# A change to a kernel

A Trainium2 kernel in raw Bass. Each change is traced through the code before it is run; then its result is given, and at the end why.

## The inputs

From the reference program:

~~~python
kernel_name = 'mk_macaron_d1_jaxref_r2_87d737'
~~~

The reference program's inputs, by name, type and shape:

~~~text
L0_attn_x: float32 [2, 4096, 512]
L0_attn_Wq: float32 [512, 512]
L0_attn_Wk: float32 [512, 512]
L0_attn_Wv: float32 [512, 512]
L0_attn_Wo: float32 [512, 512]
L0_attn_bo: float32 [512]
L0_ffn_attn_mask: bool [2048, 2048]
L0_ffn_Wg: float32 [512, 16]
L0_ffn_Wq: float32 [16, 512, 64]
L0_ffn_bq: float32 [16, 64]
L0_ffn_Wkv: float32 [16, 512, 128]
L0_ffn_bkv: float32 [16, 128]
L0_ffn_Wo: float32 [16, 64, 512]
L0_ffn_bo: float32 [512]
L0_ffn_ln_g: float32 [512]
L0_ffn_ln_b: float32 [512]
~~~

## The kernel

This version passes the check below. Parts that the changes do not touch are left out, as marked.

~~~python
from contextlib import ExitStack
import concourse.bass as bass
from concourse import mybir
P = 128
BATCH, LEN, E = 2, 4096, 512
H, D = 16, 32
QUADS = P // D
GROUPS = E // P
C = 128
CHUNKS = LEN // C
DA = D + 1
TOK = BATCH * C
# ... lines 13 to 15 left out
SUM_DOWN = 2.0 ** -27
# ... lines 17 to 19 left out
F16 = mybir.dt.float16
# ... lines 21 to 24 left out
HI, LO = 0, 1
PASSES = ((HI, HI), (HI, LO), (LO, HI))
K_STACK = (HI, HI, LO)
Q_STACK = (HI, LO, HI)
STACK = len(K_STACK) * D
RESTACKS = QUADS * len(K_STACK)
class Signal:
    def __init__(self, sem, per, by=1, base=0):
        self.sem, self.per, self.by, self.base = sem, per, by, base
    def at(self, i, k=0):
        return i * (self.per * self.by) + (self.base + self.by * (k + 1))
def wait(eng, signal, i, k=0):
    if isinstance(i, int) and i < 0:
        return
    eng.wait_ge(signal.sem, signal.at(i, k))
def build(nc, x, Wq, Wk, Wv, Wo, attn_bo, ln_g, ln_b, out):
    with ExitStack() as ctx:
        def sb(name, shape, dt=F32):
            return ctx.enter_context(nc.sbuf_tensor(name, shape, dt))
        def ps(name, shape=(P, E), dt=F32):
            return ctx.enter_context(nc.psum_tensor(name, list(shape), dt))
        def sem(name):
            return ctx.enter_context(nc.semaphore(name))
# ... lines 48 to 56 stand in the diff
        neg_half = sb("neg_half", [P, BATCH])
        half4 = sb("half4", [P, 4])
        wT = [sb(f"wT{m}", [P, 2, GROUPS, E], F16) for m in range(4)]
# ... lines 60 to 66 left out
        inv_scale = sb("inv_scale", [P, 2])
        f_bound = sb("f_bound", [P, 2])
        f_scale = sb("f_scale", [P, 2])
# ... lines 70 to 78 stand in the diff
        raw = sb("raw", [P, BATCH, 6])
        stat0 = sb("stat0", [P, BATCH, 2])
        stat1 = sb("stat1", [P, BATCH, 2])
        stat2 = sb("stat2", [P, BATCH, 2])
        var0 = sb("var0", [P, BATCH])
        var1 = sb("var1", [P, BATCH])
        var2 = sb("var2", [P, BATCH])
        rstd0 = sb("rstd0", [P, BATCH])
        rstd1 = sb("rstd1", [P, BATCH])
        rstd2 = sb("rstd2", [P, BATCH])
        minus_one = sb("minus_one", [P, BATCH])
        neg_mean = sb("neg_mean", [P, BATCH])
# ... lines 91 to 97 stand in the diff
        KS = [sb(f"KS{p}", [P, H, TOK], F16) for p in range(2)]
        KN = [sb(f"KN{p}", [P, BATCH, 2, E], F16) for p in range(2)]
        VN = [sb(f"VN{p}", [P, BATCH, 2, H, DA], F16) for p in range(2)]
        AM = sb("AM", [P, 4, E])
        A = sb("A", [P, BATCH, 2, GROUPS, E], F16)
        wnat = [A[:, m].rearrange("p f g q -> p (f g q)").bitcast(F32).rearrange("p (c e) -> p c e", c=GROUPS)
# ... lines 104 to 110 stand in the diff
        RDEN = sb("RDEN", [P, 2, H // 2])
        ATTN = sb("ATTN", [P, BATCH, E])
        AT = sb("AT", [P, BATCH, 2, E], F16)
        X2 = sb("X2", [P, BATCH, E])
        Y = sb("Y", [P, BATCH, E])
# ... lines 116 to 125 stand in the diff
        consts_done = sem("consts_done")
        pool_step = sem("pool_step")
# ... lines 128 to 145 left out
        x1bo_done = sig("x1bo_done", 1)
        g0_done, g2_done = sig("g0_done", 2), sig("g2_done", 2)
        x_gained, x1_done, xn_done = sig("x_gained", 2), sig("x1_done", 2), sig("xn_done", 2)
        xT_filled, xT_hi, xT_lo = sig("xT_filled", 2), sig("xT_hi", 2), sig("xT_lo", 2)
        q_filled, q_exp, q_relu = sig("q_filled", 2), sig("q_exp", 2), sig("q_relu", 2)
        q_phi, q_hi, q_lo = sig("q_phi", 2), sig("q_hi", 2), sig("q_lo", 2)
# ... lines 152 to 158 stand in the diff
        sc_copied, sc_cut = sig("sc_copied", 4), sig("sc_cut", 4)
# ... lines 160 to 167 stand in the diff
        y_stored = sig("y_stored", 1, 16)
        a_lo_even = sem("a_lo_even")
        last_var, last_rstd = sem("last_var"), sem("last_rstd")
# ... lines 171 to 177 stand in the diff
                self.t, self.r = t, r
                self.number = isinstance(t, int)
            def chunk(self, ahead):
                return self.t * 2 + (self.r + ahead)
            def parity(self, ahead):
                return (self.r + ahead) % 2
            def pair(self, ahead, by):
                return self.t * by + ((self.r + ahead) // 2 + 1) * by
            def has(self, ahead):
                return not self.number or 0 <= self.chunk(ahead) < steps
# ... lines 188 to 198 left out
        def pair_wait(eng, sems, st, ahead, by):
            eng.wait_ge(sems[st.parity(ahead)], st.pair(ahead, by))
        passed = {e: sem(f"passed_{e}") for e in ("sp", "pool", "dve")}
        def stand(eng, name):
            eng.sem_inc(passed[name], 1)
        block = ctx.enter_context(nc.Block())
        @block.sync
        def _(sp):
            def load_x(i):
                sp.dma_start(X[:, i], x[:, i * C:(i + 1) * C, :].rearrange("b p e -> p b e")).then_inc(x_loaded[i], 16)
            load_x(0)
            sp.dma_start(gain[:], ln_g.rearrange("(a n) -> a n", a=1).to_broadcast([P, E])).then_inc(norm_consts_loaded, 16)
            sp.dma_start(shift[:], ln_b.rearrange("(a n) -> a n", a=1).to_broadcast([P, E])).then_inc(norm_consts_loaded, 16)
            for m in W_ORDER:
                sp.dma_start(wnat[m], weights[m].rearrange("(c p) e -> p c e", p=P)).then_inc(w_loaded[m], 16)
            sp.dma_start(obias[:], attn_bo.rearrange("(a n) -> a n", a=1).to_broadcast([P, E])).then_inc(obias_loaded, 16)
            load_x(1)
            def body(st):
                n, p = st.chunk(1), st.parity(1)
                if st.has(4) and (not st.number or st.chunk(4) >= 2):
                    wait(sp, x_gained, st.chunk(2), 1)
                    stand(sp, "sp")
                    i = st.chunk(4)
                    start = i * C
                    sp.dma_start(X[:, st.parity(4)], x[:, bass.ds(start, C), :].rearrange("b p e -> p b e")).then_inc(x_loaded[st.parity(4)], 16)
# ... lines 224 to 235 stand in the diff
                                         KT[D * h:D * h + D, half]).then_inc(k_stacked[p], 16)
                if st.has(-1):
                    i = st.chunk(-1)
                    wait(sp, y_done, i, 1)
                    stand(sp, "sp")
                    sp.dma_start(out[:, bass.ds(i * C, C), :].rearrange("b p e -> p b e"), Y[:]).then_inc(y_stored.sem, 16)
                if st.has(0) and not st.has(1):
                    i = st.chunk(0)
                    for b in range(BATCH):
                        wait(sp, y_done, i, b)
                        sp.dma_start(out[b, i * C:(i + 1) * C, :], Y[:, b]).then_inc(y_stored.sem, 16)
            run_first(body)
            run(sp, body)
            sp.wait_ge(y_stored.sem, y_stored.at(steps - 2) + 16 * BATCH)
        @block.gpsimd
        def _(pool):
            g = nc.gpsimd
            count = [0]
            def link(ins):
                count[0] += 1
                ins.then_inc(pool_step, 1)
                pool.wait_ge(pool_step, count[0])
            g.memset(neg_half[:], -0.5)
            g.memset(half4[:], 0.5)
# ... lines 260 to 275 stand in the diff
                    wait(pool, rstd_done, prev)
                wait(pool, stat_done, i, 1)
                a, c = (1.0 + EPS, EPS * EPS) if double else (1.0, EPS)
                stand(pool, "pool")
                g.tensor_scalar(var[:], stat[:, :, 1], a, c, ALU.mult, ALU.add).then_inc(var_done.sem, 1)
                wait(pool, var_done, i)
                g.tensor_tensor(rstd_[:], var[:], neg_half[:], ALU.pow).then_inc(rstd_done.sem, 1)
            def norms(pair):
                at = slice(2 * pair, 2 * pair + 2)
                pool.wait_ge(norm2_done, pair + 1)
                g.partition_all_reduce(norm2_all[:, at], norm2[:, at], P, RMAX).then_inc(norm2_reduced, 1)
                pool.wait_ge(norm2_reduced, pair + 1)
                g.tensor_tensor(norm[:, at], norm2_all[:, at], half4[:, at], ALU.pow).then_inc(norm_done, 1)
            def body(st):
                s, n, f, back = st.chunk(0), st.chunk(1), st.chunk(2), st.chunk(-1)
                def x1_bias():
                    if not ATTEND:
                        pool.wait_ge(obias_loaded, 16)
                    wait(pool, x1_done, n, 1)
                    if st.has(-1):
                        wait(pool, x2_done, back, 1)
                    g.tensor_tensor(X1BO[:, st.parity(1)], X1[:],
                                    obias[:].unsqueeze(1).to_broadcast([P, BATCH, E]), ALU.add).then_inc(x1bo_done.sem, 1)
                def norm_offset():
# ... lines 300 to 303 left out
                    g.tensor_tensor(neg_mean[:], stat1[:, :, 0], minus_one[:], ALU.mult).then_inc(neg_mean_done.sem, 1)
                    wait(pool, neg_mean_done, f)
                    wait(pool, rstd1_done, f)
                    g.tensor_tensor(offset1[:], neg_mean[:], rstd1[:], ALU.mult).then_inc(offset1_done.sem, 1)
                def cut(b, hg):
# ... lines 309 to 312 left out
                    g.affine_select(out=am, in_=am, compare_op=ALU.is_ge, fill=0.0, base=0,
                                    pattern=[[0, QUADS], [1, C]], channel_multiplier=-1).then_inc(sc_cut.sem, 1)
                def split_a(b, hg):
                    k = b * GROUPS + hg
                    if not PROJECT and hg % 2 == 0:
                        return
# ... lines 319 to 330 stand in the diff
                def finish_last(b):
                    if b == 0:
                        wait(pool, y_done, back, 1)
                    wait(pool, stat2_done, s, b)
                    g.tensor_scalar(var2[:, b:b + 1], stat2[:, b, 1:2], 1.0 + EPS, EPS * EPS,
                                    ALU.mult, ALU.add).then_inc(last_var, 1)
# ... lines 337 to 339 left out
                def rstd0_of_x():
                    if PROJECT:
                        wait(pool, x1_done, n, 1)
# ... lines 343 to 350 left out
                PROJECT, ATTEND, FRONT, FINISH = st.has(1), st.has(0), st.has(2), st.has(-1)
# ... lines 352 to 383 left out
                if FRONT and not PROJECT:
                    norms(1)
                if ATTEND:
                    cut(1, 1)
                    split_a(1, 0)
                    split_a(1, 1)
# ... lines 390 to 400 stand in the diff
            run_first(body)
            run(pool, body)
        @block.scalar
        def _(act):
# ... lines 405 to 411 left out
            def w_half(j):
                m = W_ORDER[j]
                act.wait_ge(scales_done, j // 2 + 1)
                for c in range(GROUPS):
                    k = j * GROUPS + c
                    act.wait_ge(wT_filled, k + 1)
                    a.activation(wT[m][:, HI, c], W_BANKS[k][:], ACT.Copy, scale=w_scale[:, m:m + 1]).then_inc(wT_hi, 1)
            square(0)
            square(1)
            def body(st):
                s, n, f, back = st.chunk(0), st.chunk(1), st.chunk(2), st.chunk(-1)
                PROJECT, ATTEND, FRONT, FINISH = st.has(1), st.has(0), st.has(2), st.has(-1)
                def normalise(b):
# ... lines 425 to 427 left out
                    a.activation(XN[:, b], X1[:, b], ACT.Identity, bias=offset1[:, b:b + 1],
                                 scale=rstd1[:, b:b + 1]).then_inc(xn_done.sem, 1)
# ... lines 430 to 446 stand in the diff
                        wait(act, v_filled, n, 1)
                    a.activation(XT[:, HI, :, b * C:(b + 1) * C], TP[b][:].rearrange("p (c t) -> p c t", c=GROUPS),
                                 ACT.Copy, scale=X_UP).then_inc(xT_hi.sem, 1)
                def exp_relu_k(b):
# ... lines 451 to 472 stand in the diff
                    if FINISH:
                        wait(act, st_filled, back, 2 * b + 1)
                    a.activation(KN[st.parity(1)][:, b, HI], PHI[:, b], ACT.Copy, scale=f_scale[:, 1:2]).then_inc(k_hi.sem, 1)
                def copy_scores(b, hg):
                    k = b * GROUPS + hg
# ... lines 478 to 480 left out
                    elif FINISH:
                        wait(act, a_lo, back, k + 4)
                    a.activation(AM[:, k % 4], SC[hg % 2][:], ACT.Copy, scale=SUM_DOWN).then_inc(sc_copied.sem, 1)
                def split_a(b, hg):
                    k = b * GROUPS + hg
                    wait(act, sc_cut if hg % 2 else sc_masked, s, k // 2)
# ... lines 487 to 504 stand in the diff
                    if FINISH:
# ... lines 506 to 512 stand in the diff
                    act.wait_ge(consts_scaled, 2)
                    front_scale(0)
# ... lines 515 to 573 left out
                if FINISH:
                    back_scale(0, back)
                    back_scale(1, back)
                if PROJECT:
                    q_half(0)
# ... lines 579 to 594 stand in the diff
                    v_half(0)
                if ATTEND:
# ... lines 597 to 619 left out
        def _(dve):
            v = nc.vector
            count = [0]
            def link(ins):
                count[0] += 1
                ins.then_inc(dve_setup, 1)
                dve.wait_ge(dve_setup, count[0])
# ... lines 627 to 638 left out
            def row_sums(pair):
                at = slice(2 * pair, 2 * pair + 2)
# ... lines 641 to 643 left out
            def scales(pair):
                at = slice(2 * pair, 2 * pair + 2)
# ... lines 646 to 660 left out
            def w_low(j):
                m = W_ORDER[j]
                for c in range(GROUPS):
                    k = j * GROUPS + c
                    dve.wait_ge(wT_hi, k + 1)
                    v.scalar_tensor_tensor(wT[m][:, LO, c], W_BANKS[k][:], w_scale[:, m:m + 1], wT[m][:, HI, c],
                                           ALU.mult, ALU.subtract).then_inc(wT_lo, 1)
# ... lines 668 to 672 left out
            def body(st):
                s, n, f, back = st.chunk(0), st.chunk(1), st.chunk(2), st.chunk(-1)
                PROJECT, ATTEND, FRONT, FINISH = st.has(1), st.has(0), st.has(2), st.has(-1)
                def front_stats(b):
                    if b == 0:
                        pair_wait(dve, x_loaded, st, 2, 16)
                        if st.has(1):
                            wait(dve, var0_done, n)
                            wait(dve, x1_done, n, 1)
                            wait(dve, stat1_done, n, 1)
                    stats(X[:, st.parity(2), b], raw, stat0, stat0_raw, stat0_done, f, b)
# ... lines 684 to 694 stand in the diff
                    if b == 0:
# ... lines 696 to 702 stand in the diff
                    if b == 0 and st.has(1):
                        wait(dve, var1_done, n)
                    stats(X1[:, b], raw, stat1, stat1_raw, stat1_done, f, b)
                def x_low(b):
                    wait(dve, xT_hi, f, b)
                    v.scalar_tensor_tensor(XT[:, LO, :, b * C:(b + 1) * C],
                                           TP[b][:].rearrange("p (c t) -> p c t", c=GROUPS), X_UP,
                                           XT[:, HI, :, b * C:(b + 1) * C],
                                           ALU.mult, ALU.subtract).then_inc(xT_lo.sem, 1)
                def mask(b, hg):
# ... lines 713 to 720 left out
                    v.tensor_tensor(AM[:, k % 4].rearrange("p (h q) -> p h q", h=QUADS),
                                    SC[hg % 2][:].rearrange("p (h q) -> p h q", h=QUADS),
                                    causal[:].unsqueeze(1).to_broadcast([P, QUADS, C]),
                                    ALU.mult).then_inc(sc_masked.sem, 1)
                def split_a(b, hg):
                    k = b * GROUPS + hg
                    wait(dve, a_hi, s, k)
# ... lines 728 to 744 stand in the diff
                    v.scalar_tensor_tensor(KN[st.parity(1)][:, b, LO], PHI[:, b], f_scale[:, 1:2],
# ... lines 746 to 752 stand in the diff
                    k = 2 * b + hf
                    wait(dve, av_filled, s, k)
                    av = AV[hf][:, 0:2 * QUADS * DA].rearrange("p (h d) -> p h d", d=DA)
                    if b == 1:
                        wait(dve, attn_done, s, hf)
                    elif FINISH:
                        wait(dve, attn_done, back, 2 + hf)
                    v.tensor_scalar(DEN[:, hf], av[:, :, D], den_eps[:], None, ALU.add).then_inc(den_done.sem, 1)
                    wait(dve, den_done, s, k)
                    v.reciprocal(RDEN[:, hf], DEN[:, hf]).then_inc(rden_done.sem, 1)
                    wait(dve, rden_done, s, k)
                    if FINISH and hf == 0:
                        wait(dve, attnT_filled, back, b)
# ... lines 766 to 782 stand in the diff
                                           ALU.mult, ALU.subtract).then_inc(attnT_lo.sem, 1)
                def add_out(b):
                    wait(dve, out_filled, s, b)
                    if b == 0:
                        wait(dve, x1bo_done, s)
# ... lines 788 to 807 stand in the diff
                    if last:
                        wait(dve, y_stored, back)
# ... lines 810 to 816 stand in the diff
                    front_stats(1)
                if FRONT and not PROJECT:
# ... lines 819 to 828 left out
                    x_low(1)
                    row_sums(1)
                    w_low(1)
                    scales(1)
                    return
                if ATTEND and not PROJECT:
                    back_gain(0, back)
                    back_gain(1, back)
                    mask(0, 0)
                    mask(0, 2)
                    split_a(0, 0)
                    mask(1, 0)
                    split_a(0, 2)
                    mask(1, 2)
                    quotient(0, 0)
                    split_a(1, 0)
                    quotient(0, 1)
                    split_a(1, 2)
                    quotient(1, 0)
                    quotient(1, 1)
                    attn_low(0)
                    back_y(0, back)
                    back_y(1, back)
                    attn_low(1)
                    add_out(0)
                    back_gain(0, s, True)
                    add_out(1)
                    back_gain(1, s, True)
                    back_y(0, s, True)
                    back_y(1, s, True)
# ... lines 859 to 891 left out
                    low_q(0)
                if ATTEND:
# ... lines 894 to 927 stand in the diff
                if FRONT:
                    x_low(1)
# ... lines 930 to 934 left out
        def _(pe):
            t_ = nc.tensor
            pe.wait_ge(consts_done, 1)
            pe.wait_ge(zeroed, 1)
            def w_transposes(first, last):
                for k in range(first, last):
                    m, c = W_ORDER[k // GROUPS], k % GROUPS
                    pe.wait_ge(w_loaded[m], 16)
                    if k >= W_REUSE:
                        pe.wait_ge(wT_lo, k - len(SC + AV) + 1)
                    for o in range(GROUPS):
                        ins = t_.transpose(W_BANKS[k][:, o * P:(o + 1) * P],
                                           wnat[m][:, o, c * P:(c + 1) * P], ident[:])
                    ins.then_inc(wT_filled, 1)
# ... lines 949 to 968 stand in the diff
                        for c, w, m in todo:
                            ins = t_.matmul(PJ[pr][:, g * TOK:(g + 1) * TOK], wT[0][:, w, c, fb * P:(fb + 1) * P],
                                            XT[:, m, c, :], start=(c, w, m) == todo[0], stop=(c, w, m) == todo[-1])
                    ins.then_inc(q_filled.sem, 1)
                def project_k(b):
                    if not ATTEND:
                        pe.wait_ge(wT_lo, GROUPS)
                    wait(pe, xT_lo, n, b)
                    if FINISH:
                        wait(pe, x2_done, back, b)
                    elif ATTEND:
                        wait(pe, v_lo, s, b)
                    project(1, b, k_filled)
# ... lines 982 to 1003 stand in the diff
                        pair_wait(pe, q_stacked, st, 0, 16 * RESTACKS)
                        pair_wait(pe, k_stacked, st, 0, 16 * RESTACKS)
                    reader = sc_copied if hg % 2 else sc_masked
# ... lines 1007 to 1010 left out
                    for h in range(QUADS):
                        head = hg * QUADS + h
                        ins = t_.matmul(SC[hg % 2][:, h * C:(h + 1) * C], KS[cur][0:STACK, head, b * C:(b + 1) * C],
                                        QS[cur][0:STACK, head, b * C:(b + 1) * C], start=True, stop=True)
                    ins.then_inc(sc_filled.sem, 1)
                def attend(b, hf):
                    wait(pe, a_lo, s, b * GROUPS + 2 * hf + 1)
                    if not PROJECT:
                        pe.wait_ge(a_lo_even, 2 * b + hf + 1)
                    if FINISH and hf == 0:
                        wait(pe, s_lo, back, b)
                    if b == 1:
                        wait(pe, attn_done, s, hf)
                    elif FINISH:
                        wait(pe, attn_done, back, 2 + hf)
                    for g in range(2):
                        hg = 2 * hf + g
                        w_ = QUADS * DA
# ... lines 1029 to 1031 left out
                        for h in range(QUADS):
                            for w, m in PASSES:
                                ins = t_.matmul(AV[hf][:, g * w_ + h * DA:g * w_ + (h + 1) * DA],
                                                A[:, b, w, hg, h * C:(h + 1) * C], VN[cur][:, b, m, hg * QUADS + h, :],
                                                start=False, stop=(h == QUADS - 1 and (w, m) == PASSES[-1]))
                    ins.then_inc(av_filled.sem, 1)
# ... lines 1038 to 1071 stand in the diff
                    w_transposes(0, W_REUSE)
                    x_transposes(0)
# ... lines 1074 to 1109 left out
                if ATTEND:
                    scores(0, 2)
# ... lines 1112 to 1120 stand in the diff
                    scores(1, 0)
                    attend(0, 0)
# ... lines 1123 to 1169 left out
~~~

## The check

Each version is built for the chip and then run in the instruction-level simulator with its race detector on. The run must end, and the outputs must be finite and agree with the reference within bounds. A version can fail by a data race, a semaphore race, a deadlock, NaN or inf, wrong values, a read of memory that it has not written, or a refusal by the build. The simulator fills memory that was never written with NaN and refuses most reads of bytes that still belong to an earlier tile. The race detector takes semaphore waits and drains, with what follows from them, as order. Queue order serves between TensorE's matmuls and transposes, except in the row-tile case below; on another engine it does not order a compute instruction's write after an earlier compute instruction's read, whatever the distance. It also counts as data races, when nothing orders them, two engines on one PSUM bank and 32-partition quadrant, reads included; two matmuls from different row tiles of one tiling mode into one bank and quadrant; and two Pool instructions in which different Q7 cores both read or both write the same 16 partitions, the cores being counted from each operand's start partition. A wait on an engine's compute instruction covers its earlier compute instructions. Most reads of SBUF or PSUM bytes last written under another tensor's name are refused, padding included.

## Change 1, to the kernel above

~~~diff
--- before.py
+++ after.py
@@ -48,9 +48,8 @@
         def sig(name, per, by=1, base=0):
             return Signal(sem(name), per, by, base)
         ident = sb("ident", [P, P])
-        ident16 = sb("ident16", [P, P], F16)
         causal = sb("causal", [P, P])
-        blocks = sb("blocks", [P, QUADS, DA])
+        diag = sb("diag", [P, QUADS])
         gain = sb("gain", [P, E])
         shift = sb("shift", [P, E])
         obias = sb("obias", [P, E])
@@ -70,9 +69,6 @@
         den_eps = sb("den_eps", [P, 1])
         out_scale = sb("out_scale", [P, 1])
         X = sb("X", [P, 2, BATCH, E])
-        G0 = sb("G0", [P, BATCH, E])
-        G2 = sb("G2", [P, BATCH, E])
-        GAINED = sb("GAINED", [P, BATCH, E])
         X1 = sb("X1", [P, BATCH, E])
         X1BO = sb("X1BO", [P, 2, BATCH, E])
         XN = sb("XN", [P, BATCH, E])
@@ -91,7 +87,6 @@
         offset1 = sb("offset1", [P, BATCH])
         XT = sb("XT", [P, 2, GROUPS, TOK], F16)
         PHI = sb("PHI", [P, 4, E])
-        RELU = sb("RELU", [P, 2, E])
         QT = [sb(f"QT{p}", [P, 2, GROUPS, TOK], F16) for p in range(2)]
         KT = sb("KT", [P, 2, GROUPS, TOK], F16)
         QS = [sb(f"QS{p}", [P, H, TOK], F16) for p in range(2)]
@@ -104,7 +99,6 @@
                 for m in range(2)]
         wnat += [QS[m][:].rearrange("p h t -> p (h t)").bitcast(F32).rearrange("p (c e) -> p c e", c=GROUPS)
                  for m in range(2)]
-        DELTA = sb("DELTA", [P, 2, 2 * QUADS * DA])
         S = sb("S", [P, BATCH, 2, 2 * QUADS * DA])
         SH = sb("SH", [P, BATCH, 2, 2, 2 * QUADS * DA], F16)
         DEN = sb("DEN", [P, 2, H // 2])
@@ -116,10 +110,10 @@
         raw2 = sb("raw2", [P, BATCH, 6])
         wsq = Y[:, 0]
         TP = [ps(f"TP{i}") for i in range(2)]
-        PJ = [ps(f"PJ{i}") for i in range(2)]
+        PJ2 = ps("PJ", (P, 2, E))
+        PJ = [PJ2[:, i] for i in range(2)]
         SC = [ps(f"SC{i}") for i in range(2)]
         AV = [ps(f"AV{i}") for i in range(2)]
-        TP16 = [t[:].bitcast(F16) for t in TP]
         w_loaded = [sem(f"w_loaded{m}") for m in range(4)]
         norm_consts_loaded = sem("norm_consts_loaded")
         obias_loaded = sem("obias_loaded")
@@ -152,7 +146,7 @@
         k_filled, k_exp, k_relu = sig("k_filled", 2), sig("k_exp", 2), sig("k_relu", 2)
         k_phi, k_hi, k_lo = sig("k_phi", 2), sig("k_hi", 2), sig("k_lo", 2)
         v_filled, v_hi, v_lo = sig("v_filled", 2), sig("v_hi", 2), sig("v_lo", 2)
-        kT_filled, kT_copied = sig("kT_filled", 2), sig("kT_copied", 2)
+        k_turned = sig("k_turned", BATCH, 16)
         q_stacked = [sem(f"q_stacked{p}") for p in range(2)]
         k_stacked = [sem(f"k_stacked{p}") for p in range(2)]
         sc_filled, sc_masked = sig("sc_filled", 8), sig("sc_masked", 4)
@@ -160,8 +154,8 @@
         a_hi, a_lo = sig("a_hi", 8), sig("a_lo", 8)
         av_filled, den_done, rden_done, attn_done = (sig("av_filled", 4), sig("den_done", 4),
                                                      sig("rden_done", 4), sig("attn_done", 4))
-        st_filled, delta_done = sig("st_filled", 4), sig("delta_done", 4)
-        s_added, s_hi, s_lo = sig("s_added", 4), sig("s_hi", 2), sig("s_lo", 2)
+        st_filled = sig("st_filled", 4)
+        s_added, s_hi, s_lo = sig("s_added", 2), sig("s_hi", 2), sig("s_lo", 2)
         attnT_filled, attnT_hi, attnT_lo = sig("attnT_filled", 2), sig("attnT_hi", 2), sig("attnT_lo", 2)
         out_filled, x2_done = sig("out_filled", 2), sig("x2_done", 2)
         x2_gained, y_done = sig("x2_gained", 2), sig("y_done", 2)
@@ -171,7 +165,7 @@
         steps = CHUNKS
         weights = (Wq, Wk, Wv, Wo)
         W_ORDER = (1, 0, 2, 3)
-        W_BANKS = PJ + (SC + AV) * 3 + SC
+        W_BANKS = [PJ2[:, i] for i in range(2)] + (SC + AV) * 3 + SC
         W_REUSE = len(PJ + SC + AV)
         class Step:
             def __init__(self, t, r):
@@ -224,12 +218,22 @@
                 if st.has(1):
                     if st.has(-1):
                         wait(sp, sc_filled, st.chunk(-1), 7)
+                        stand(sp, "sp")
+                    if st.has(0):
+                        pair_wait(sp, k_stacked, st, 0, 16 * RESTACKS)
+                        stand(sp, "sp")
+                    for b in range(BATCH):
+                        wait(sp, k_lo, n, b)
+                        stand(sp, "sp")
+                        sp.dma_start_transpose(KT[:, :, :, b * C:(b + 1) * C].rearrange("p f c t -> p (f c) t"),
+                                               KN[p][:, b].rearrange("p f e -> p (f e)")).then_inc(k_turned.sem, 16)
                     for half, j in sorted((half, j) for j, half in enumerate(Q_STACK)):
                         wait(sp, q_lo if half == LO else q_hi, n, 1)
                         for h in range(QUADS):
                             sp.dma_start(QS[p][D * j:D * j + D, h::QUADS, :],
                                          QT[p][D * h:D * h + D, half]).then_inc(q_stacked[p], 16)
-                    wait(sp, kT_copied, n, 1)
+                    wait(sp, k_turned, n, BATCH - 1)
+                    stand(sp, "sp")
                     for j, half in enumerate(K_STACK):
                         for h in range(QUADS):
                             sp.dma_start(KS[p][D * j:D * j + D, h::QUADS, :],
@@ -260,16 +264,15 @@
             g.memset(minus_one[:], -1.0)
             g.memset(ident[:], 0.0)
             link(g.memset(causal[:], SUM_DOWN))
-            g.memset(blocks[:], SUM_DOWN)
+            g.memset(diag[:], SUM_DOWN)
             link(g.affine_select(out=ident[:], in_=ident[:], compare_op=ALU.not_equal, fill=1.0, base=0,
                                  pattern=[[-1, P]], channel_multiplier=1))
             link(g.affine_select(out=causal[:], in_=causal[:], compare_op=ALU.is_ge, fill=0.0, base=0,
                                  pattern=[[1, P]], channel_multiplier=-1))
-            link(g.affine_select(out=blocks[:], in_=blocks[:], compare_op=ALU.is_ge, fill=0.0, base=0,
-                                 pattern=[[-D, QUADS], [0, DA]], channel_multiplier=1))
-            link(g.affine_select(out=blocks[:], in_=blocks[:], compare_op=ALU.is_ge, fill=0.0, base=D - 1,
-                                 pattern=[[D, QUADS], [0, DA]], channel_multiplier=-1))
-            g.tensor_copy(ident16[:], ident[:]).then_inc(consts_done, 1)
+            link(g.affine_select(out=diag[:], in_=diag[:], compare_op=ALU.is_ge, fill=0.0, base=0,
+                                 pattern=[[-D, QUADS]], channel_multiplier=1))
+            g.affine_select(out=diag[:], in_=diag[:], compare_op=ALU.is_ge, fill=0.0, base=D - 1,
+                            pattern=[[D, QUADS]], channel_multiplier=-1).then_inc(consts_done, 1)
             pool.wait_ge(zeroed, 1)
             def rstd(var, var_done, rstd_, rstd_done, stat, stat_done, i, prev, double):
                 if prev is not None:
@@ -319,12 +322,6 @@
                     wait(pool, a_hi, s, k)
                     g.tensor_tensor(A[:, b, LO, hg], AM[:, k % 4], A[:, b, HI, hg],
                                     ALU.subtract).then_inc(a_lo.sem, 1 if PROJECT else 2)
-                def add_s(b, hf):
-                    wait(pool, delta_done, s, 2 * b + hf)
-                    if hf == 0 and st.has(-1):
-                        wait(pool, s_hi, back, b)
-                        wait(pool, s_lo, back, b)
-                    g.tensor_tensor(S[:, b, hf], S[:, b, hf], DELTA[:, hf], ALU.add).then_inc(s_added.sem, 1)
                 def split_s(b):
                     wait(pool, s_hi, s, b)
                     g.tensor_tensor(SH[:, b, LO], S[:, b], SH[:, b, HI], ALU.subtract).then_inc(s_lo.sem, 1)
@@ -390,11 +387,6 @@
                     cut(1, 3)
                     split_a(1, 2)
                     split_a(1, 3)
-                    add_s(0, 0)
-                    add_s(0, 1)
-                if ATTEND:
-                    add_s(1, 0)
-                    add_s(1, 1)
                 if ATTEND:
                     split_s(0)
                     split_s(1)
@@ -430,17 +422,21 @@
                 def front_scale(b):
                     wait(act, rstd0_done, f)
                     if PROJECT:
-                        wait(act, x_gained, n, b)
-                    a.activation(G0[:, b], gain[:], ACT.Identity, bias=1.0, scale=rstd0[:, b:b + 1]).then_inc(g0_done.sem, 1)
+                        wait(act, xT_lo, n, b)
+                    a.activation(TP[b][:], gain[:], ACT.Identity, bias=1.0, scale=rstd0[:, b:b + 1]).then_inc(g0_done.sem, 1)
                 def back_scale(b, i, last=False):
                     if last:
                         act.wait_ge(last_rstd, b + 1)
-                        wait(act, x2_gained, back, b)
+                        wait(act, attnT_lo, s, b)
                     else:
                         wait(act, rstd2_done, i)
-                        if st.has(-2):
-                            wait(act, x2_gained, st.chunk(-2), b)
-                    a.activation(G2[:, b], gain[:], ACT.Identity, bias=1.0, scale=rstd2[:, b:b + 1]).then_inc(g2_done.sem, 1)
+                        if FRONT:
+                            wait(act, x1_done, f, b)
+                        elif PROJECT:
+                            wait(act, xT_lo, n, b)
+                        else:
+                            wait(act, attnT_lo, back, b)
+                    a.activation(TP[b][:], gain[:], ACT.Identity, bias=1.0, scale=rstd2[:, b:b + 1]).then_inc(g2_done.sem, 1)
                 def x_half(b):
                     wait(act, xT_filled, f, b)
                     if PROJECT:
@@ -451,22 +447,20 @@
                     wait(act, k_filled, n, b)
                     if ATTEND:
                         wait(act, k_lo, s, b)
-                        wait(act, q_phi, s, b)
-                    a.activation(PHI[:, b], PJ[b][:], ACT.Exp, scale=inv_scale[:, 1:2]).then_inc(k_exp.sem, 1)
-                    a.activation(RELU[:, b], PJ[b][:], ACT.Relu, scale=inv_scale[:, 1:2]).then_inc(k_relu.sem, 1)
+                    a.activation(PHI[:, b], PJ[b], ACT.Exp, scale=inv_scale[:, 1:2]).then_inc(k_exp.sem, 1)
+                    a.activation(PJ[b], PJ[b], ACT.Relu, scale=inv_scale[:, 1:2]).then_inc(k_relu.sem, 1)
                 def exp_relu_q(pr):
                     wait(act, q_filled, n, pr)
                     if ATTEND:
-                        wait(act, q_lo, s, pr)
-                    wait(act, k_phi, n, pr)
-                    a.activation(PHI[:, 2 + pr], PJ[pr][:], ACT.Exp, scale=inv_scale[:, 0:1]).then_inc(q_exp.sem, 1)
-                    a.activation(RELU[:, pr], PJ[pr][:], ACT.Relu, scale=inv_scale[:, 0:1]).then_inc(q_relu.sem, 1)
+                        wait(act, q_phi, s, pr)
+                    a.activation(PHI[:, 2 + pr], PJ[pr], ACT.Exp, scale=inv_scale[:, 0:1]).then_inc(q_exp.sem, 1)
+                    a.activation(PJ[pr], PJ[pr], ACT.Relu, scale=inv_scale[:, 0:1]).then_inc(q_relu.sem, 1)
                 def q_half(pr):
                     wait(act, q_phi, n, pr)
                     if FINISH and pr == 0:
                         wait(act, av_filled, back, 3)
                         pair_wait(act, q_stacked, st, -1, 16 * RESTACKS)
-                    a.activation(QT[st.parity(1)][:, HI, 2 * pr:2 * pr + 2], PHI[:, 2 + pr].rearrange("p (g t) -> p g t", g=2),
+                    a.activation(QT[st.parity(1)][:, HI, 2 * pr:2 * pr + 2], PJ[pr].rearrange("p (g t) -> p g t", g=2),
                                  ACT.Copy, scale=f_scale[:, 0:1]).then_inc(q_hi.sem, 1)
                 def k_half(b):
                     wait(act, k_phi, n, b)
@@ -487,18 +481,11 @@
                     if hg == 0 and FINISH:
                         wait(act, av_filled, back, 2 * b + 1)
                     a.activation(A[:, b, HI, hg], AM[:, k % 4], ACT.Copy).then_inc(a_hi.sem, 1)
-                def kT(b):
-                    wait(act, kT_filled, n, b)
-                    if ATTEND and b == 0:
-                        pair_wait(act, k_stacked, st, 0, 16 * RESTACKS)
-                    a.activation(KT[:, :, :, b * C:(b + 1) * C],
-                                 TP16[b].rearrange("p (f c t) -> p f c t", f=2, c=GROUPS),
-                                 ACT.Copy).then_inc(kT_copied.sem, 1)
                 def v_half(b):
                     wait(act, v_filled, n, b)
                     if FINISH:
                         wait(act, st_filled, back, 2 * b + 1)
-                    a.activation(VN[st.parity(1)][:, b, HI, :, 0:D], PJ[b][:].rearrange("p (h d) -> p h d", h=H),
+                    a.activation(VN[st.parity(1)][:, b, HI, :, 0:D], PJ[b].rearrange("p (h d) -> p h d", h=H),
                                  ACT.Copy, scale=V_SCALE).then_inc(v_hi.sem, 1)
                 def attn_half(b):
                     wait(act, attnT_filled, s, b)
@@ -506,7 +493,7 @@
                         wait(act, out_filled, back, b)
                     a.activation(AT[:, b, HI], TP[b][:], ACT.Copy, scale=ATTN_UP).then_inc(attnT_hi.sem, 1)
                 def s_half(b):
-                    wait(act, s_added, s, 2 * b + 1)
+                    wait(act, s_added, s, b)
                     wait(act, av_filled, s, 2 * b + 1)
                     a.activation(SH[:, b, HI], S[:, b], ACT.Copy).then_inc(s_hi.sem, 1)
                 if FRONT and not PROJECT:
@@ -579,16 +566,12 @@
                     q_half(1)
                 if ATTEND:
                     copy_scores(1, 1)
-                if PROJECT:
-                    kT(0)
                 if ATTEND:
                     split_a(1, 0)
                     split_a(1, 1)
                 if FRONT and PROJECT and not ATTEND:
                     normalise(0)
                     normalise(1)
-                if PROJECT:
-                    kT(1)
                 if ATTEND:
                     copy_scores(1, 3)
                 if PROJECT:
@@ -684,11 +667,7 @@
                 def front_gain(b):
                     wait(dve, stat0_done, f, b)
                     wait(dve, g0_done, f, b)
-                    if st.has(-2):
-                        wait(dve, y_done, st.chunk(-2), b)
-                    elif PROJECT:
-                        wait(dve, x1_done, n, b)
-                    v.scalar_tensor_tensor(GAINED[:, b], X[:, st.parity(2), b], stat0[:, b, 0:1], G0[:, b],
+                    v.scalar_tensor_tensor(TP[b][:], X[:, st.parity(2), b], stat0[:, b, 0:1], TP[b][:],
                                            ALU.subtract, ALU.mult).then_inc(x_gained.sem, 1)
                 def front_x1(b):
                     wait(dve, x_gained, f, b)
@@ -696,7 +675,7 @@
                         if st.has(1):
                             wait(dve, x1bo_done, n)
                             wait(dve, xn_done, n, 1)
-                    v.scalar_tensor_tensor(X1[:, b], GAINED[:, b], stat0[:, b, 0:1], shift[:],
+                    v.scalar_tensor_tensor(X1[:, b], TP[b][:], stat0[:, b, 0:1], shift[:],
                                            ALU.add, ALU.add).then_inc(x1_done.sem, 1)
                 def front_stats1(b):
                     wait(dve, x1_done, f, b)
@@ -728,17 +707,17 @@
                     v.tensor_tensor(A[:, b, LO, hg], AM[:, k % 4], A[:, b, HI, hg], ALU.subtract).then_inc(a_lo_even, 1)
                 def phi_q(pr):
                     wait(dve, q_relu, n, pr)
-                    v.scalar_tensor_tensor(PHI[:, 2 + pr], PHI[:, 2 + pr], 1.0, RELU[:, pr],
+                    v.scalar_tensor_tensor(PJ[pr], PHI[:, 2 + pr], 1.0, PJ[pr],
                                            ALU.min, ALU.add).then_inc(q_phi.sem, 1)
                 def low_q(pr):
                     wait(dve, q_hi, n, pr)
                     v.scalar_tensor_tensor(QT[st.parity(1)][:, LO, 2 * pr:2 * pr + 2],
-                                           PHI[:, 2 + pr].rearrange("p (g t) -> p g t", g=2), f_scale[:, 0:1],
+                                           PJ[pr].rearrange("p (g t) -> p g t", g=2), f_scale[:, 0:1],
                                            QT[st.parity(1)][:, HI, 2 * pr:2 * pr + 2],
                                            ALU.mult, ALU.subtract).then_inc(q_lo.sem, 1)
                 def phi_k(b):
                     wait(dve, k_relu, n, b)
-                    v.scalar_tensor_tensor(PHI[:, b], PHI[:, b], 1.0, RELU[:, b],
+                    v.scalar_tensor_tensor(PHI[:, b], PHI[:, b], 1.0, PJ[b],
                                            ALU.min, ALU.add).then_inc(k_phi.sem, 1)
                 def low_k(b):
                     wait(dve, k_hi, n, b)
@@ -746,7 +725,7 @@
                                            KN[st.parity(1)][:, b, HI], ALU.mult, ALU.subtract).then_inc(k_lo.sem, 1)
                 def low_v(b):
                     wait(dve, v_hi, n, b)
-                    v.scalar_tensor_tensor(VN[st.parity(1)][:, b, LO, :, 0:D], PJ[b][:].rearrange("p (h d) -> p h d", h=H),
+                    v.scalar_tensor_tensor(VN[st.parity(1)][:, b, LO, :, 0:D], PJ[b].rearrange("p (h d) -> p h d", h=H),
                                            V_SCALE, VN[st.parity(1)][:, b, HI, :, 0:D],
                                            ALU.mult, ALU.subtract).then_inc(v_lo.sem, 1)
                 def quotient(b, hf):
@@ -766,17 +745,18 @@
                     v.tensor_tensor(ATTN[:, b, hf * (E // 2):(hf + 1) * (E // 2)].rearrange("p (h d) -> p h d", d=D),
                                     av[:, :, 0:D], RDEN[:, hf].unsqueeze(2).to_broadcast([P, H // 2, D]),
                                     ALU.mult).then_inc(attn_done.sem, 1)
-                def delta(b, hf):
-                    k = 2 * b + hf
-                    wait(dve, st_filled, s, k)
-                    if b == 1:
-                        wait(dve, s_added, s, hf)
-                    elif FINISH:
-                        wait(dve, s_added, back, 2 + hf)
-                    v.tensor_tensor(DELTA[:, hf].rearrange("p (g w) -> p g w", g=2),
-                                    PJ[hf][:, 0:2 * QUADS * DA].rearrange("p (g w) -> p g w", g=2),
-                                    blocks[:].rearrange("p h d -> p (h d)").unsqueeze(1).to_broadcast([P, 2, QUADS * DA]),
-                                    ALU.mult).then_inc(delta_done.sem, 1)
+                def add_s(b):
+                    wait(dve, st_filled, s, 2 * b + 1)
+                    if FINISH:
+                        wait(dve, s_hi, back, b)
+                        wait(dve, s_lo, back, b)
+                    new = PJ2[:].rearrange("p f (g w) -> p (f g) w", g=2)
+                    old = S[:, b].rearrange("p f (g w) -> p (f g) w", g=2)
+                    for h in range(QUADS):
+                        at = slice(h * DA, (h + 1) * DA)
+                        ins = v.scalar_tensor_tensor(old[:, :, at], new[:, :, at], diag[:, h:h + 1], old[:, :, at],
+                                                     ALU.mult, ALU.add)
+                    ins.then_inc(s_added.sem, 1)
                 def attn_low(b):
                     wait(dve, attnT_hi, s, b)
                     v.scalar_tensor_tensor(AT[:, b, LO], TP[b][:], ATTN_UP, AT[:, b, HI],
@@ -788,20 +768,14 @@
                         if FINISH:
                             wait(dve, y_done, back, 1)
                             wait(dve, var2_done, back)
-                    v.scalar_tensor_tensor(X2[:, b], PJ[b][:], out_scale[:], X1BO[:, st.parity(0), b],
+                    v.scalar_tensor_tensor(X2[:, b], PJ[b], out_scale[:], X1BO[:, st.parity(0), b],
                                            ALU.mult, ALU.add).then_inc(x2_done.sem, 1)
                     wait(dve, x2_done, s, b)
                     stats(X2[:, b], raw2, stat2, stat2_raw, stat2_done, s, b)
                 def back_gain(b, i, last=False):
-                    if FRONT:
-                        wait(dve, x1_done, f, b)
-                    elif PROJECT:
-                        wait(dve, x1_done, n, b)
-                    elif last:
-                        wait(dve, y_done, back, b)
                     wait(dve, stat2_done, i, b)
                     wait(dve, g2_done, i, b)
-                    v.scalar_tensor_tensor(GAINED[:, b], X2[:, b], stat2[:, b, 0:1], G2[:, b],
+                    v.scalar_tensor_tensor(TP[b][:], X2[:, b], stat2[:, b, 0:1], TP[b][:],
                                            ALU.subtract, ALU.mult).then_inc(x2_gained.sem, 1)
                 def back_y(b, i, last=False):
                     wait(dve, x2_gained, i, b)
@@ -810,7 +784,7 @@
                     elif b == 0:
                         if st.has(-2):
                             wait(dve, y_stored, st.chunk(-2))
-                    v.scalar_tensor_tensor(Y[:, b], GAINED[:, b], stat2[:, b, 0:1], shift[:],
+                    v.scalar_tensor_tensor(Y[:, b], TP[b][:], stat2[:, b, 0:1], shift[:],
                                            ALU.add, ALU.add).then_inc(y_done.sem, 1)
                 if FRONT:
                     front_stats(0)
@@ -894,34 +868,31 @@
                     mask(1, 0)
                 if FINISH:
                     back_gain(0, back)
+                    back_gain(1, back)
                 if ATTEND:
                     quotient(0, 0)
                 if PROJECT:
                     low_q(1)
                 if ATTEND:
                     mask(1, 2)
-                if FINISH:
-                    back_gain(1, back)
-                if PROJECT:
-                    low_v(0)
-                if ATTEND:
-                    quotient(0, 1)
-                    delta(0, 0)
-                if PROJECT:
-                    low_v(1)
-                if ATTEND:
-                    quotient(1, 0)
-                    delta(0, 1)
-                    attn_low(0)
-                    quotient(1, 1)
-                    delta(1, 0)
-                    delta(1, 1)
-                    attn_low(1)
-                if FRONT:
-                    x_low(0)
                 if FINISH:
                     back_y(0, back)
                     back_y(1, back)
+                if PROJECT:
+                    low_v(0)
+                if ATTEND:
+                    quotient(0, 1)
+                if PROJECT:
+                    low_v(1)
+                if ATTEND:
+                    quotient(1, 0)
+                    add_s(0)
+                    attn_low(0)
+                    quotient(1, 1)
+                    add_s(1)
+                    attn_low(1)
+                if FRONT:
+                    x_low(0)
                 if ATTEND:
                     add_out(0)
                     add_out(1)
@@ -949,20 +920,20 @@
             def body(st):
                 s, n, f, back = st.chunk(0), st.chunk(1), st.chunk(2), st.chunk(-1)
                 PROJECT, ATTEND, FRONT, FINISH = st.has(1), st.has(0), st.has(2), st.has(-1)
-                cur, nxt = st.parity(0), st.parity(1)
+                cur = st.parity(0)
                 def x_transposes(b):
                     wait(pe, xn_done, f, b)
                     if ATTEND:
                         wait(pe, attnT_lo, s, b)
-                    elif PROJECT:
-                        wait(pe, kT_copied, n, b)
+                    else:
+                        wait(pe, x1_done, f, b)
                     for c in range(GROUPS):
                         ins = t_.transpose(TP[b][:, c * P:(c + 1) * P], XN[:, b, c * P:(c + 1) * P], ident[:])
                     ins.then_inc(xT_filled.sem, 1)
                 def project_q(pr):
                     if not ATTEND:
                         pe.wait_ge(wT_lo, 2 * GROUPS)
-                    wait(pe, k_relu, n, pr)
+                    wait(pe, k_phi, n, pr)
                     for g in range(2):
                         fb = 2 * pr + g
                         todo = [(c, w, m) for c in range(GROUPS) for w, m in PASSES]
@@ -982,22 +953,14 @@
                 def project_v(b):
                     if not ATTEND:
                         pe.wait_ge(wT_lo, 3 * GROUPS)
-                    wait(pe, q_relu, n, b)
+                    wait(pe, q_lo, n, b)
                     project(2, b, v_filled)
                 def project(m_, b, filled):
                     todo = [(c, w, m) for c in range(GROUPS) for w, m in PASSES]
                     for c, w, m in todo:
-                        ins = t_.matmul(PJ[b][:], XT[:, w, c, b * C:(b + 1) * C], wT[m_][:, m, c, :],
+                        ins = t_.matmul(PJ[b], XT[:, w, c, b * C:(b + 1) * C], wT[m_][:, m, c, :],
                                         start=(c, w, m) == todo[0], stop=(c, w, m) == todo[-1])
                     ins.then_inc(filled.sem, 1)
-                def k_transposes(b):
-                    wait(pe, k_lo, n, b)
-                    wait(pe, xT_lo, n, b)
-                    for half in (HI, LO):
-                        for c in range(GROUPS):
-                            at = (half * GROUPS + c) * P
-                            ins = t_.transpose(TP16[b][:, at:at + P], KN[nxt][:, b, half, c * P:(c + 1) * P], ident16[:])
-                    ins.then_inc(kT_filled.sem, 1)
                 def scores(b, hg):
                     k = b * GROUPS + hg
                     if k == 0:
@@ -1038,34 +1001,32 @@
                 def update(b, hf):
                     w_ = QUADS * DA
                     if b == 1:
-                        wait(pe, delta_done, s, hf)
+                        wait(pe, s_added, s, 0)
                     else:
                         wait(pe, v_lo, n, hf)
                     for g in range(2):
                         hg = 2 * hf + g
                         for w, m in PASSES:
-                            ins = t_.matmul(PJ[hf][:, g * w_:(g + 1) * w_], KN[cur][:, b, w, hg * P:(hg + 1) * P],
+                            ins = t_.matmul(PJ[hf][:, g * (E // 2):g * (E // 2) + w_], KN[cur][:, b, w, hg * P:(hg + 1) * P],
                                             VN[cur][:, b, m, hg * QUADS:(hg + 1) * QUADS, :],
                                             start=(w, m) == PASSES[0], stop=(w, m) == PASSES[-1])
                     ins.then_inc(st_filled.sem, 1)
                 def attn_transposes(b):
                     wait(pe, attn_done, s, 2 * b + 1)
-                    if PROJECT:
-                        wait(pe, kT_copied, n, b)
-                    else:
-                        wait(pe, attnT_lo, back, b)
+                    if FINISH:
+                        wait(pe, y_done, back, b)
                     for c in range(GROUPS):
                         ins = t_.transpose(TP[b][:, c * P:(c + 1) * P], ATTN[:, b, c * P:(c + 1) * P], ident[:])
                     ins.then_inc(attnT_filled.sem, 1)
                 def project_out(b):
                     wait(pe, attnT_lo, s, b)
                     if PROJECT:
-                        wait(pe, delta_done, s, 2 + b)
+                        wait(pe, s_added, s, 1)
                     else:
                         wait(pe, x2_done, back, b)
                     todo = [(c, w, m) for c in range(GROUPS) for w, m in PASSES]
                     for c, w, m in todo:
-                        ins = t_.matmul(PJ[b][:], AT[:, b, w, c * C:(c + 1) * C], wT[3][:, m, c, :],
+                        ins = t_.matmul(PJ[b], AT[:, b, w, c * C:(c + 1) * C], wT[3][:, m, c, :],
                                         start=(c, w, m) == todo[0], stop=(c, w, m) == todo[-1])
                     ins.then_inc(out_filled.sem, 1)
                 if FRONT and not PROJECT:
@@ -1112,9 +1073,6 @@
                     scores(0, 3)
                 if PROJECT and (FINISH or not ATTEND):
                     project_q(1)
-                if PROJECT:
-                    k_transposes(0)
-                    k_transposes(1)
                 if PROJECT and not ATTEND:
                     w_transposes(3 * GROUPS, 4 * GROUPS)
                 if ATTEND:
~~~

### Trace

1. Hunks in order.
- Constants: `ident16` and `blocks` go; `diag` [128,4] arrives.
- Buffers `G0`, `G2`, `GAINED`, `RELU`, `DELTA` go.
- PSUM: two `PJ` tensors become `PJ2` [128,2,512] with AP views; `TP16` goes.
- Semaphores: `kT_*` gives way to `k_turned` (2 per chunk, by 16); `delta_done` goes; `s_added` has 2 per chunk.
- `W_BANKS` is rebuilt from `PJ2`.
- SP issues two `dma_start_transpose` from `KN` to `KT`.
- Pool builds `diag` and loses `add_s`.
- ACT: the gain scales write `TP`; Relu writes `PJ` in place; `q_half` reads `PJ`; `kT` goes.
- DVE: gains run in `TP`; `phi_q` writes `PJ`; `add_s` is four operations over `PJ2`; steady-state calls are reordered.
- PE: new waits, a 256-column group stride in `update`, `k_transposes` removed.

2. Is `PJ2` legal? It holds 2*512*4 = 4096 bytes, two banks. With TP (2), SC (2) and AV (2) that makes eight. A matmul into `PJ[b]` covers 512 fp32, one bank. `update` writes columns 0..131 and 256..387, inside its bank. `len(PJ + SC + AV)` is still 6. Its space and shapes fit.

3. `diag`: does it hold the block mask? After the two selects, column h keeps 2^-27 where p-32h >= 0 and 31+32h-p >= 0, so partitions 32h..32h+31. The last select increments `consts_done`, and that wait covers the earlier ones. DVE's wait on `consts_done` is in omitted lines, if it exists; PE's is printed, and `st_filled` comes from PE, which waited `consts_done`, so `add_s` is ordered after it anyway.

4. The DMA transpose: source [128, 1024] fp16, destination `(f c)` = 8 blocks by 128 in SBUF, issued from SP. The Trainium skill's DMA page asks for a 2-byte dtype, an SBUF destination, partitions a multiple of 16, and HWDGE; all hold. Block f*4+c lands at `KT[:, f, c]`, matching the old layout. Both DMAs share `k_turned`, but SP waits `at(n,1)` = 32n+32, the full count of both. At n=0 that is 32. One issuing stream only, so no second transposing stream.

5. Are `KT` and `KN` free? `KT` was read by the previous K restacks; `pair_wait(sp, k_stacked, st, 0, ...)` comes first. `KN[p]` is rewritten two chunks later after `st_filled(back, 2b+1)`. That PE update follows `scores(back)`, which waited `k_stacked(back)`, itself issued after `k_turned(back)`. This chain closes both.

6. `exp_relu_k(b)` on ACT:
`a.activation(PHI[:, b], PJ[b], ACT.Exp, ...).then_inc(k_exp.sem, 1)`
`a.activation(PJ[b], PJ[b], ACT.Relu, ...).then_inc(k_relu.sem, 1)`
Exp reads `PJ[b]`; Relu writes `PJ[b]`. Before, Relu wrote `RELU`, so both only read the bank. Does anything order Relu's write after Exp's read? The waits are `k_filled(n,b)` and `k_lo(s,b)`, both in front of Exp. Nothing waits on `k_exp` between the two printed lines. The check says queue order on such an engine does not order a write after an earlier read. Chunk 0, b=0: Exp reads 512 columns on 128 partitions, and Relu overwrites the same bytes with no wait on `k_exp` reaching 1. That is an unordered pair.

7. `exp_relu_q(pr)` has the same shape: Exp reads `PJ[pr]`, Relu writes it, with no wait on `q_exp`. Can a later wait help? `phi_q` waits `q_relu`, which orders DVE after both, not Relu after Exp. The passing code waits on its own engine for write-after-read elsewhere: `DEN` is rewritten after `wait(dve, attn_done, s, hf)`, and Pool's `var` after `rstd_done`. So the gap is a new kind of pair here.

8. Other `PJ` uses. `phi_q` waits `q_relu` and writes in place; `q_half` waits `q_phi`; `low_q` waits `q_hi`; `project_v` now waits `q_lo`; `project_q` waits `k_phi`, the last reader of K in `PJ`. Those are ordered.

9. `add_s(b)` reads both banks after `st_filled(s,2b+1)`. Both updates of b=0 have then finished; `update(1, hf)` waits `s_added(s,0)`, and `project_out` waits `s_added(s,1)`. The four operations touch disjoint `S` columns. `S` is rewritten after `s_hi` and `s_lo` of `back`. `s_half` waits `s_added(s,b)`, matching the count of one per batch.

10. `TP` in a middle step: `xT_lo(n)` -> `front_scale` -> `front_gain` -> `front_x1` -> `back_scale` (waits `x1_done(f)`) -> `back_gain` -> `back_y` -> `attn_transposes` (waits `y_done(back,b)`) -> `attn_low` -> `x_transposes` (waits `attnT_lo`). In that step DVE now runs both `back_y` before `attn_low(0)`, so the cycle is open.

11. Last step, s=31, ATTEND and FINISH without PROJECT. The DVE branch is untouched: `quotient(1, 1)`, `attn_low(0)`, then `back_y(0, back)`. `attn_low(0)` needs `attnT_hi(31,0)`, from `attn_half(0)`, which needs `attnT_filled(31,0)`. PE's `attn_transposes(0)` now has `if FINISH: wait(pe, y_done, back, b)`: `y_done.at(30,0)` = 61. The 61st increment comes from `back_y(0, 30)`, queued behind `attn_low(0)` on DVE. DVE waits for ACT, ACT for PE, PE for DVE: a circular wait on every schedule, in the last chunk.

12. Weighing: two faults stand. The deadlock of step 11 is certain but lies in chunk 31. The unordered Exp read and Relu write of step 6 is present at chunk 0 and again at every chunk, so a race detector that runs along meets it long before the last step. The forecast is a data race on the `PJ` bank between the two ACT instructions, with the deadlock as what would remain if that pair went unreported.

Verdict before the run: it fails with a data race (chance of passing: 2 in 100).

### Result

The version deadlocked.

~~~text
DeadlockException: Deadlock detected!
simulate(): machine quiescent with 14 timeline(s) still parked — deadlock:
  Core 0: DVE waits for ACT, ACT waits for PE, PE waits for DVE.
  The program has branches, so an instruction said to be still to come may never run.
  Core 0: DVE is stuck at I-3363 (TensorScalarPtr, kernel.py:762): attnT_hi (Sem179) is 62 and must be >= 63. ACT I-2034 (Activation, kernel.py:494) would add 1, but comes 1 instruction after I-2033, where ACT is stuck; 1 more instruction would add to it.
  Core 0: ACT is stuck at I-2033 (EventSemaphore, just before kernel.py:494): attnT_filled (Sem178) is 62 and must be >= 63. PE I-6377 (Matmult, kernel.py:1019) would add 1, but comes 3 instructions after I-6374, where PE is stuck; 1 more instruction would add to it.
  Core 0: PE is stuck at I-6374 (Matmult, kernel.py:1019): y_done (Sem184) is 60 and must be >= 61. DVE I-3366 (TensorScalarPtr, kernel.py:787) would add 1, but comes 2 instructions after I-3363, where DVE is stuck; 3 more instructions would add to it.
  Core 0: SP is stu
~~~

## Trying a fix

Step 11 found this cycle. DVE at `attnT_hi` 62 of 63 is `attn_low(0)` of chunk 31, ACT at `attnT_filled` 62 of 63 is `attn_half(0)`, and PE at `y_done` 60 of 61 is `attn_transposes(0)`. The SP line is cut. Both `back_y` calls must precede `attn_low(0)`.

~~~diff
--- before.py
+++ after.py
@@ -821,7 +821,7 @@
                     quotient(1, 0)
                     quotient(1, 1)
-                    attn_low(0)
                     back_y(0, back)
                     back_y(1, back)
+                    attn_low(0)
                     attn_low(1)
                     add_out(0)
~~~

`back_y` of chunk 30 needs only its own gains and the store of chunk 29, so it no longer stands behind `attnT_hi` of chunk 31. PE can then pass its waits for 61 and 62. No count or buffer changes. The main risk is the pair of step 6: Relu writes `PJ[b]` with no wait after Exp's read. Chance of passing: 42 in 100.

The patched version passed the check.

The run confirms that the cycle is gone and that the Exp and Relu pair drew no report; the patched version was not run on a chip. The patch cures the fault and keeps the change. "Both `back_y` calls must precede `attn_low(0)`" is too strong: only `back_y(0, back)` must, and `back_y(1, back)` could follow it ahead of `attn_low(1)`. By the printed waits, ahead of the masks is another place.

## Why change 1 failed

The deciding rule is in the code and message: an increment queued behind a wait cannot satisfy what that wait depends on. In the passing kernel the last chunk's `attn_transposes` waited `attnT_lo` of `back`, and `back_y` read the separate `GAINED`, so this order was harmless. A chip would hang too (not run); the Trainium skill's debugging page names unsatisfiable waits as a cause of hangs.

The trace in hindsight. Step 12 went wrong. It ranked "the unordered Exp read and Relu write of step 6" ahead of the cycle that step 11 had closed.

Step 6 applied the check's sentence about a write after an earlier read, step 7 did the same for the `exp_relu_q` pair, and step 12 assumed that the detector would report them. The failing run names no race in 31 earlier chunks. The patched version leaves `a.activation(PJ[b], PJ[b], ACT.Relu, ...)` as it was and passed, so it still has the pair and the detector did not object to it.

That disagrees with the check's wording as step 6 read it. Why the pair is accepted is not shown, and the pass settles nothing about the chip.

Before the run, the printed code showed a cycle closed on every schedule. It offered no printed wait on `k_exp` to clear the pair, so only the ranking could have been more cautious. The counts in step 11 stand.

To carry over. When a change, such as a buffer merge, adds or moves a cross-engine wait, walk every special branch, the last step above all, and check that the awaited increment is not queued behind something that depends on the waiter. Rank a cycle closed on every schedule above a suspected same-engine race like the pair of step 6, where the second instruction overwrites in place exactly what both read.
